# A change to a kernel

A Trainium2 kernel in raw Bass for eight cores. Each change is traced through the code before it is run; then its result is given, and at the end why.

## The inputs

From the reference program:

~~~python
kernel_name = 'mk_adj_resnorm_d1_adj_r2_5cf552'
_drawn_inputs = setup_inputs
def setup_inputs(seed: int=0):
    np.random.seed(seed)
    _w = jnp.asarray
    def _rec_inputs():
        import jax
        import jax.numpy as jnp
        _gk = jax.random.key(seed)
        x = 7.22e-05 + 1 * jax.random.normal(jax.random.fold_in(_gk, 1), (8, 1024, 512), jnp.float32)
        _a = jax.random.bernoulli(jax.random.fold_in(_gk, 2), 0.00390625, (1024, 1024))
        _a = jnp.logical_or(_a, jnp.eye(1024, dtype=bool))
        _af = _a.astype(jnp.float32)
        adj = _af
        return (x, adj)
    x, adj = _rec_inputs()
    def _L0_gnn_setup():
        import jax, jax.numpy as jnp
        import numpy as np
        EPS = 1e-08
        def _row_stochastic_causal(A, causal_mask):
            A = A * causal_mask
            deg = jnp.maximum(A.sum(axis=-1, keepdims=True), EPS)
            return A / deg
        key = jax.random.key(seed)
        k = jax.random.split(key, 5)
        B, N, D = (4, 1024, 512)
        s = 1.0 / np.sqrt(D)
        h = jax.random.normal(k[0], (B, N, D), dtype=jnp.float32)
        W_lang = jax.random.normal(k[1], (D, D), dtype=jnp.float32) * s
        W_grav = jax.random.normal(k[2], (D, D), dtype=jnp.float32) * s
        W_V = jax.random.normal(k[3], (D, D), dtype=jnp.float32) * s
        W_O = jax.random.normal(k[4], (D, D), dtype=jnp.float32) * s
        causal_mask = jnp.tril(jnp.ones((N, N), dtype=jnp.float32))
        gate_logit = jnp.zeros((), jnp.float32)
        log_sigma = jnp.zeros((), jnp.float32)
        return {'h': h, 'causal_mask': causal_mask, 'W_lang': W_lang, 'W_grav': W_grav, 'W_V': W_V, 'W_O': W_O, 'gate_logit': gate_logit, 'log_sigma': log_sigma}
    _L0_gnn_all = _L0_gnn_setup()
    _L0_gnn_in = {k: v for k, v in _L0_gnn_all.items() if k in ('W_lang', 'W_grav', 'W_V', 'W_O', 'gate_logit', 'log_sigma')}
    del _L0_gnn_all
    return {'x': x, 'adj': adj, 'L0_gnn_W_lang': _L0_gnn_in['W_lang'], 'L0_gnn_W_grav': _L0_gnn_in['W_grav'], 'L0_gnn_W_V': _L0_gnn_in['W_V'], 'L0_gnn_W_O': _L0_gnn_in['W_O'], 'L0_gnn_gate_logit': _L0_gnn_in['gate_logit'], 'L0_gnn_log_sigma': _L0_gnn_in['log_sigma']}
def setup_inputs(seed=0):
    import zlib
    import numpy as np
    out = dict(_drawn_inputs(seed))
    spreads = {}
    factors = {}
    for name, (base, spread) in spreads.items():
        noise = np.random.default_rng([zlib.crc32(name.encode()), seed]).standard_normal(out[name].shape)
        drawn = base * np.exp(spread * noise) if base else spread * noise
        out[name] = jnp.asarray(drawn.astype(out[name].dtype))
    for name, factor in factors.items():
        out[name] = (out[name] * factor).astype(out[name].dtype)
    return out
~~~

## The kernel

This version passes the check below. Parts that the changes do not touch are left out, as marked.

~~~python
from contextlib import ExitStack
import concourse.bass as bass
from concourse import mybir
P = 128
F32 = mybir.dt.float32
F16 = mybir.dt.float16
U32 = mybir.dt.uint32
ALU = mybir.AluOpType
ACT = mybir.ActivationFunctionType
AX_X = mybir.AxisListType.X
CORES = 8
EPS = 1e-8
LN_EPS = 1e-5
K_SCALE = 2.0 ** 13
TOP = 4.0
EXPONENT = 0x7F800000
BANK = 512
BANKS = 8
DMA = 16
WARM_UP = 12
HI, LO = 0, 1
L, G = 0, 1
WL, WG, WV, WO, WVO = range(5)
def program(nc, x, xT, adj, WlT, Wg_blocks, Wv, WoT, gate_logit, log_sigma, y):
    N, D = x.shape
    NT = N // P
    DC = D // P
    HALVES = N // BANK
    UPPER = NT * (NT - 1) // 2
    DIAG = 2 * UPPER
    row_base = [sum(NT - 1 - r for r in range(i)) for i in range(NT)]
    HALF = NT // 2
# ... lines 33 to 40 left out
    SETUP = len(setup_jobs)
    RAW = DC
    G_FROM = 2 * DC
    ZS = 4 * DC
    def zs_to(n):
        return min(n + 1, ZS)
    SETUP_BANKS = 7
    TOP_BANK = 7
# ... lines 49 to 54 left out
    LAST = NT - 1
    GRAM_BANKS = (2, 0)
    turn_jobs = [(i, j, min(j + BANK // P, NT)) for i in range(LAST) for j in range(i + 1, NT, BANK // P)]
    turns_of = [[n for n, job in enumerate(turn_jobs) if job[0] == i] for i in range(NT)]
    def late_turns(i):
        return turns_of[i - 1][1:] if i > 0 else []
    def turns_to(i):
        return sum(len(turns) for turns in turns_of[:i + 1])
    V_FIRST = 3
    v_before_turn = [(3,), (5,)] + [()] * (NT - 2)
    v_around_turn = [(4,), (6,), (7,)] + [()] * (NT - 3)
    KT_SLOTS = 4
    out_in_row = [()] * 3 + [(0,), (1,), (2,), (3,), (4,)]
    residual_in_row = [()] * 4 + [(0,), (1,), (2,), (3,)]
    normalise_in_row = [()] * 5 + [(0,), (1,), (2,)]
    out_banks = [4, 5] * (NT // 2)
    def rest(in_row):
        return range(in_row[LAST][-1] + 1, NT)
    with ExitStack() as ctx:
        def sb(name, shape, dt=F32):
            return ctx.enter_context(nc.sbuf_tensor(name, shape, dt))
        def signal(name):
            return ctx.enter_context(nc.semaphore(name))
        banks = ctx.enter_context(nc.psum_tensor("banks", [P, BANKS, BANK], F32))
        gram = [banks[:, b:b + 2, :].rearrange("p b n -> p (b n)") for b in GRAM_BANKS]
        proj = [banks[:, 4, :], banks[:, 5, :]]
        row_ps = [banks[:, 6, :], banks[:, 7, :]]
        turn_ps = banks[:, 6, :]
        deg_ps = banks[:, 7, 0:2 * P]
        spread_ps = banks[:, 7, 2 * P:4 * P]
        mask = sb("mask", [P, NT * NT, P])
        wl = sb("wl", [P, 2, DC, D], F16)
        wg = sb("wg", [P, 2, DC, D], F16)
        wvo = sb("wvo", [P, 2, DC, D], F16)
        ident = sb("ident", [P, P])
        xT32 = sb("xT32", [P, HALVES, DC, BANK])
        xs = sb("xs", [P, 2, DC, N], F16)
        z = [sb("zl", [P, 2, DC, N], F16), sb("zg", [P, 2, DC, N], F16)]
        vo = sb("vo", [P, 2, NT, D], F16)
        low_l = sb("low_l", [P, HALF * NT + HALF * HALF, P])
        low_g_late = sb("low_g_late", [P, HALF * HALF, P])
        acc = [sb("acc_l", [P, LAST, P]), sb("acc_g", [P, LAST, P])]
        rn_b = sb("rn_b", [P, N])
        nsq_b = sb("nsq_b", [P, N])
        rmask = sb("rmask", [P, N - P])
        a_row = sb("a_row", [P, 2, N - P])
        e_row = sb("e_row", [P, 2, N - P])
        coef_b = sb("coef_b", [P, 2, 2, P])
        wpart = sb("wpart", [P, 3, DC])
        wmax = sb("wmax", [P, 5])
        wtop = sb("wtop", [P, 5])
        wscale = sb("wscale", [P, 5])
        wtmp = sb("wtmp", [P, 6])
        xpart = sb("xpart", [P, len(x_pieces)])
        xmax = sb("xmax", [P, 1])
        xtop = sb("xtop", [P, 1])
        sx = sb("sx", [P, 1])
        xtmp = sb("xtmp", [P, 1])
        fraw = sb("fraw", [P, 1])
        gate = sb("gate", [P, 1])
        lsig = sb("lsig", [P, 1])
        gtmp = sb("gtmp", [P, 4])
        fixed = sb("fixed", [P, 4])
        bc = sb("bc", [P, 8])
        sq = sb("sq", [P, 2, NT])
        norm = sb("norm", [P, NT])
        rn = sb("rn", [P, NT])
        nsq = sb("nsq", [P, NT])
        half = sb("half", [P, NT])
        mhalf = sb("mhalf", [P, 1])
        low_deg = sb("low_deg", [P, NT, 2])
        row_deg = sb("row_deg", [P, NT, 2])
        weight = sb("weight", [P, NT, 2])
        dinv = sb("dinv", [P, NT, 2])
        coef = sb("coef", [P, NT, 2])
        stats = sb("stats", [P, NT, 2, 6])
        mv = sb("mv", [P, NT, 2])
        lnp = sb("lnp", [P, NT, 3])
        x_loaded = [signal(f"x_piece{n}_loaded") for n in range(len(x_pieces))]
        wl_loaded = [signal(f"wl{c}_loaded") for c in range(DC)]
        w_loaded = {n: [signal(f"w{n}_half{h}_loaded") for h in range(2)] for n in (WG, WV, WO)}
        scalars_loaded = signal("scalars_loaded")
        mask_loaded = signal("mask_loaded")
        rows_loaded = signal("rows_loaded")
        y_stored = signal("y_stored")
        proj_ready = signal("proj_ready")
        top_spread = signal("top_spread")
        gram_ready = [signal("gram_l_ready"), signal("gram_g_ready")]
        spread_ready = signal("spread_ready")
        turn_ready = signal("turn_ready")
        deg_ready = signal("deg_ready")
        coef_spread = signal("coef_spread")
        out_ready = signal("out_ready")
        x_hi = [signal(f"x_half{h}_hi") for h in range(HALVES)]
# ... lines 149 to 152 left out
        e_scaled = signal("e_scaled")
        coef_b_ready = signal("coef_b_ready")
        turn_hi = signal("turn_hi")
        low_hi = signal("low_hi")
# ... lines 157 to 167 left out
        row_g_ready = signal("row_g_ready")
        coef_ready = signal("coef_ready")
        low_l_scaled = signal("low_l_scaled")
        low_added = signal("low_added")
        k_formed = signal("k_formed")
# ... lines 173 to 193 left out
        def flat(t, axes):
            return t[:].rearrange(axes)
# ... lines 196 to 198 left out
        def low_row(k, i):
            if i < HALF:
                return low_blocks[k][0][:, i * NT + i + 1:(i + 1) * NT, :]
            i -= HALF
            return low_blocks[k][1][:, i * HALF + i + 1:(i + 1) * HALF, :]
        def low_columns(k, i):
            runs = [(slice(0, min(i + 1, HALF)), low_blocks[k][0][:, i:min(i, HALF - 1) * NT + i + 1:NT, :])]
            if i >= HALF:
                runs.append((slice(HALF, i + 1),
                             low_blocks[k][1][:, i - HALF:(i - HALF) * HALF + i - HALF + 1:HALF, :]))
            return runs
        def low_diagonal(k):
            return [(slice(0, HALF), low_blocks[k][0][:, 0:(HALF - 1) * (NT + 1) + 1:NT + 1, :]),
                    (slice(HALF, NT), low_blocks[k][1][:, 0:HALF * HALF:HALF + 1, :])]
        def mask_up(i):
            return mask[:, row_base[i]:row_base[i] + LAST - i, :]
        def mask_low(i):
            return mask[:, UPPER + row_base[i]:UPPER + row_base[i] + LAST - i, :]
        def tiles(row):
            return row.rearrange("p (t q) -> p t q", q=P)
        def gram_cols(i):
            if i < HALF:
                return slice((i + 1) * P, N)
            start = (i + 1) % 2 * BANK
            return slice(start, start + (LAST - i) * P)
# ... lines 224 to 227 left out
        def in_parts(t):
            return t.rearrange("p (h c e) -> p h c e", h=2, c=DC)
# ... lines 230 to 235 left out
        def kt_part(i, part, columns):
            return kt[i % KT_SLOTS][:, part, columns, :]
        last_in_bank = [max(n for n in range(SETUP) if n % SETUP_BANKS == b) for b in range(SETUP_BANKS)]
        def setup_bank(n):
            return banks[:, n % SETUP_BANKS, :]
        def z_part(k, part, c, h):
            return z[k][:, part, c, halves[h]]
        def top_ps(column):
            return banks[:, TOP_BANK, column * P:(column + 1) * P]
# ... lines 245 to 249 left out
        def _(sp):
            for c in range(DC):
                sp.dma_start(w32[WL][:, c, :], WlT[c * P:(c + 1) * P, :]).then_inc(wl_loaded[c], DMA)
            sp.wait_ge(x_loaded[-2], DMA)
            for n, src in ((WG, Wg_blocks.rearrange("c p d e -> p c (d e)")),
                           (WV, Wv.rearrange("(c p) e -> p c e", p=P)), (WO, WoT.rearrange("(c p) e -> p c e", p=P))):
                for h in range(2):
                    chunks = slice(h * DC // 2, (h + 1) * DC // 2)
                    sp.dma_start(w32[n][:, chunks, :], src[:, chunks, :]).then_inc(w_loaded[n][h], DMA)
            sp.dma_start(gate[:], gate_logit.broadcast_to([P, 1])).then_inc(scalars_loaded, DMA)
            sp.dma_start(lsig[:], log_sigma.broadcast_to([P, 1])).then_inc(scalars_loaded, DMA)
            sp.dma_start(mask[:], adj).then_inc(mask_loaded, DMA)
            sp.wait_ge(proj_ready, SETUP + NT)
            sp.dma_start(rows, x.rearrange("(t p) d -> p t d", p=P)).then_inc(rows_loaded, DMA)
            for i in range(LAST):
                sp.wait_ge(y_ready, i + 1)
                sp.dma_start(y_rows[i], rows[:, i, :]).then_inc(y_stored, DMA)
            for n, cols in enumerate(halves_of_d):
                sp.wait_ge(y_half_ready, n + 1)
                sp.dma_start(y_rows[LAST][:, cols], rows[:, LAST, cols]).then_inc(y_stored, DMA)
            sp.wait_ge(y_stored, DMA * (NT + 1))
        @block.tensor
        def _(pe):
            def three_passes(out, left, right, done, x_half=None, w_part=None, right_part=None, between=None):
                passes = [(c, a, b) for a, b in ((HI, HI), (HI, LO), (LO, HI)) for c in range(DC)]
                if x_half is not None:
                    passes = [(c, a, b) for c in range(DC) for a, b in ((HI, HI), (LO, HI), (HI, LO))]
                for n, (c, a, b) in enumerate(passes):
                    if x_half is not None and a == HI:
                        pe.wait_ge((x_hi, x_lo)[b][x_half], c + 1)
                    if w_part is not None and (a, b) == (HI, HI) and c == 0:
                        pe.wait_ge(w_hi, w_part + 1)
                    if w_part is not None and (a, b) == (LO, HI) and c == 0:
                        pe.wait_ge(w_lo, w_part - DC + 1)
                    if right_part is not None and n in (0, DC):
                        pe.wait_ge((w_hi, w_lo)[n // DC], right_part + 1 - (n // DC) * DC)
                    if between is not None:
                        between(n, len(passes))
                    last = nc.tensor.matmul(out, left(a, c), right(b, c), start=(n == 0), stop=(n == len(passes) - 1))
                if done is not None:
                    last.then_inc(done, 1)
            def bank_free(n):
                if setup_jobs[n][0] != "wvo":
                    pe.wait_ge(proj_drained, zs_to(n))
                else:
                    pe.wait_ge(proj_hi, n + 1)
            def v_job(t, between=None):
                if t < 2:
                    bank_free(last_in_bank[4 + t])
                else:
                    pe.wait_ge(proj_drained, ZS + t - 1)
                three_passes(proj[t % 2], lambda a, d: xs[:, a, d, t * P:(t + 1) * P],
                             lambda a, d: wvo[:, a, d, :], proj_ready, right_part=pieces_of[WVO][0] if t == 0 else None,
                             between=between)
            def spread(n, column, ready):
                pe.wait_ge(ready, 1)
                if n > 0:
                    pe.wait_ge(spread_read, HALVES * n)
                for h in range(HALVES):
                    for t in range(BANK // P):
                        col = column[:, h * BANK // P + t:h * BANK // P + t + 1]
                        last = nc.tensor.transpose(row_ps[h][:, t * P:(t + 1) * P], col.broadcast_to([P, P]), ident[:])
                    last.then_inc(spread_ready, 1)
            def gram_passes(pieces, tokens, k):
                for c in range(DC):
                    for n, (l, r) in enumerate(((HI, HI), (HI, LO), (LO, HI))):
                        for place, others in pieces:
                            last = nc.tensor.matmul(gram[k][:, place], z[k][:, l, c, tokens], z[k][:, r, c, others],
                                                    start=(c == 0 and n == 0), stop=(c == DC - 1 and n == 2))
                return last
            def diagonal(k):
                for b in range(HALVES):
                    bank_free(last_in_bank[GRAM_BANKS[k] + b])
                for t in range(NT):
                    if k == G and t == NT - 2:
                        spread_top("wvo")
                    cols = slice(t * P, (t + 1) * P)
                    last = gram_passes([(cols, cols)], cols, k)
                last.then_inc(gram_ready[k], 1)
            def gram_row(i, k):
                pe.wait_ge(gram_drained[k], i + 1 if i < HALF else i)
                place = gram_cols(i)
                pieces = [(max(place.start, h * BANK), min(place.stop, (h + 1) * BANK)) for h in range(HALVES)]
                shift = (i + 1) * P - place.start
                gram_passes([(slice(a, e), slice(a + shift, e + shift)) for a, e in pieces if a < e],
                            slice(i * P, (i + 1) * P), k).then_inc(gram_ready[k], 1)
            def degrees(i):
                if i == 0:
                    pe.wait_ge(low_l_ready, 1)
                    pe.wait_ge(low_g_ready, 1)
                    pe.wait_ge(spread_read, 2 * HALVES)
                else:
                    for k in (L, G):
                        pe.wait_ge(acc_ready[k], i)
                    pe.wait_ge(coef_b_ready, i)
                for k in (L, G):
                    tile = acc[k][:, i - 1, :] if i > 0 else low_blocks[k][0][:, 0, :]
                    last = nc.tensor.transpose(deg_ps[:, k * P:(k + 1) * P], tile, ident[:])
                last.then_inc(deg_ready, 1)
            def spread_coef(i):
                pe.wait_ge(coef_ready, i + 1)
                for k in (L, G):
                    last = nc.tensor.transpose(spread_ps[:, k * P:(k + 1) * P],
                                               coef[:, i, k:k + 1].broadcast_to([P, P]), ident[:])
                last.then_inc(coef_spread, 1)
            def turn(n):
                i, start, end = turn_jobs[n]
                pe.wait_ge(k_formed, i + 1)
                if n > 0:
                    pe.wait_ge(turn_drained, n)
                else:
                    pe.wait_ge(spread_read, 2 * HALVES)
                for j in range(start, end):
                    last = nc.tensor.transpose(turn_ps[:, (j - start) * P:(j - start + 1) * P],
                                               a_row[:, i % 2, (j - i - 1) * P:(j - i) * P], ident[:])
                last.then_inc(turn_ready, 1)
            def out_product(i, out, cols, between=None):
                left = kt[i % KT_SLOTS]
                passes = [(j, a, b) for a, b in ((HI, HI), (HI, LO), (LO, HI)) for j in range(NT)]
                for n, (j, a, b) in enumerate(passes):
# ... lines 370 to 372 left out
                    if n == 2 * NT:
                        pe.wait_ge(turn_drained, turns_to(i))
                        pe.wait_ge(low_lo, i + 1)
                    if between is not None:
                        between(n, len(passes))
                    last = nc.tensor.matmul(out, left[:, a, j, :], vo[:, b, j, cols],
                                            start=(n == 0), stop=(n == len(passes) - 1))
                last.then_inc(out_ready, 1)
            def out_row(i, between=None):
                pe.wait_ge(proj_drained, ZS + NT)
                before = [r for r in range(i) if out_banks[r] == out_banks[i]]
                if before:
                    pe.wait_ge(out_drained, before[-1] + 1)
                if i < LAST:
                    out_product(i, banks[:, out_banks[i], :], slice(0, D), between)
                else:
                    pe.wait_ge(gram_drained[G], NT)
                    for part in range(2):
                        out_product(i, last_out[part][:, 0:D // 2], halves_of_d[part])
            def left_first_half():
                for d in range(DC):
                    pe.wait_ge(wl_loaded[d], DMA)
                    pe.wait_ge(x_loaded[d], DMA)
                    for c in range(DC):
                        last = nc.tensor.matmul(setup_bank(c), w32[WL][:, d, c * P:(c + 1) * P], xT32[:, 0, d, :],
                                                start=(d == 0), stop=(d == DC - 1))
                        if d == DC - 1:
# ... lines 400 to 404 left out
            def left_second_half():
                for d in range(DC):
                    for n, (a, b) in enumerate(((HI, HI), (LO, HI), (HI, LO))):
# ... lines 408 to 411 left out
                        for c in range(DC):
                            if (d, n) == (0, 0) and RAW + c >= SETUP_BANKS:
                                bank_free(RAW + c - SETUP_BANKS)
                            last = nc.tensor.matmul(setup_bank(RAW + c), wl[:, a, d, c * P:(c + 1) * P],
                                                    xs[:, b, d, halves[1]], start=(d == 0 and n == 0),
                                                    stop=(d == DC - 1 and n == 2))
# ... lines 418 to 421 left out
            def z_job(n, k, c, h):
                x_half = h if n == G_FROM + DC else None
                w_part = pieces_of[WG][c // 2] if n < G_FROM + DC else None
                three_passes(setup_bank(n), lambda a, d: wg[:, a, c, d * P:(d + 1) * P],
                             lambda a, d: xs[:, a, d, halves[h]], proj_ready, x_half=x_half, w_part=w_part)
            maxima_of = {"l": wmax[:, WL:WL + 1], "x": xmax[:], "g": wmax[:, WG:WG + 1], "vo": wmax[:, WV:WO + 1],
                         "wvo": wmax[:, WVO:WVO + 1]}
            def spread_top(name):
                maxima = maxima_of[name]
                pe.wait_ge(top_found, tops[name])
                for column in range(maxima.shape[1]):
                    last = nc.tensor.transpose(top_ps(column), maxima[:, column:column + 1].broadcast_to([P, P]), ident[:])
                last.then_inc(top_spread, 1)
# ... lines 435 to 461 left out
                def turning(n, passes):
                    if n == passes // 2:
                        spread_coef(i)
                    if n == 3 * passes // 4:
                        for first in turns_of[i][:1]:
                            turn(first)
# ... lines 468 to 483 left out
        def _(act):
            for n, (h, c0, c1) in enumerate(x_pieces):
                nc.scalar.dma_start(xT32[:, h, c0:c1, :], xT[h, :, c0:c1, :]).then_inc(x_loaded[n], DMA)
            def split_x(h, c):
                scale = sx[:] if h == 1 else 1.0
                nc.scalar.activation(xs[:, HI, c, halves[h]], xT32[:, h, c, :], ACT.Identity,
                                     scale=scale).then_inc(x_hi[h], 1)
            def split_w(piece):
                n, c0, c1 = w_pieces[piece]
                nc.scalar.activation(w_split[n][:, HI, c0:c1, :], w32[n][:, c0:c1, :], ACT.Identity,
                                     scale=wscale[:, n:n + 1]).then_inc(w_hi, 1)
            def z_hi(n, job):
                act.wait_ge(proj_ready, n + 1)
                if n < RAW:
                    last = nc.scalar.activation(z_part(job[0], HI, *job[1:]), setup_bank(n), ACT.Identity, scale=fraw[:])
                else:
                    last = nc.scalar.copy(z_part(job[0], HI, *job[1:]), setup_bank(n))
                last.then_inc(proj_hi, 1)
            act.wait_ge(scale_ready, scales["l"])
# ... lines 503 to 505 left out
            for n, (what, job) in enumerate(setup_jobs):
                if n < RAW:
                    split_x(1, n)
                if what == "wvo":
                    act.wait_ge(proj_ready, n + 1)
                    nc.scalar.copy(w32[WVO][:, job, :], setup_bank(n)).then_inc(proj_hi, 1)
                else:
                    z_hi(n, job)
# ... lines 514 to 526 left out
            def v_hi(t):
                act.wait_ge(proj_ready, SETUP + t + 1)
                nc.scalar.copy(vo[:, HI, t, :], proj[t % 2]).then_inc(proj_hi, 1)
            def diagonal_exponents():
                act.wait_ge(gram_drained[G], 1)
                for _, run in low_diagonal(G):
                    last = nc.scalar.activation(run, run, ACT.Exp, scale=bc[:, 3:4])
                last.then_inc(exp_done, 1)
            def exponent(i):
                act.wait_ge(gram_drained[G], i + 2)
                part = e_row[:, i % 2, 0:(LAST - i) * P]
                nc.scalar.activation(part, part, ACT.Exp, scale=bc[:, 3:4]).then_inc(exp_done, 1)
            def scale_exponent(i):
                act.wait_ge(coef_ready, i + 1)
                part = e_row[:, i % 2, 0:(LAST - i) * P]
                nc.scalar.activation(part, part, ACT.Identity, scale=coef[:, i, G:G + 1]).then_inc(e_scaled, 1)
            def copy_coef(i):
                act.wait_ge(coef_spread, i + 1)
                if i >= 2:
                    act.wait_ge(low_added, i - 1)
                nc.scalar.copy(coef_b[:, i % 2].rearrange("p k q -> p (k q)"), spread_ps).then_inc(coef_b_ready, 1)
            def slot_free(i):
                if i >= KT_SLOTS:
                    act.wait_ge(out_ready, i - KT_SLOTS + 1)
            def turned(n):
                i, start, end = turn_jobs[n]
                slot_free(i)
                act.wait_ge(turn_ready, n + 1)
                nc.scalar.copy(kt_part(i, HI, slice(start, end)),
                               tiles(turn_ps[:, 0:(end - start) * P])).then_inc(turn_hi, 1)
            def low_column(i):
                slot_free(i)
                act.wait_ge(low_added, i + 1)
                for columns, run in low_columns(L, i):
                    last = nc.scalar.copy(kt_part(i, HI, columns), run)
                last.then_inc(low_hi, 1)
            def normalise(i):
                act.wait_ge(ln_ready, i + 1)
                nc.scalar.activation(rows[:, i, :], rows[:, i, :], ACT.Identity, scale=lnp[:, i, 1:2],
                                     bias=lnp[:, i, 2:3]).then_inc(y_ready, 1)
# ... lines 567 to 595 left out
        def _(dve):
            links = [0]
            def link(ins):
                links[0] += 1
                ins.then_inc(vec_link, 1)
                dve.wait_ge(vec_link, links[0])
            def scale_from(out, top, tmp):
                link(nc.vector.tensor_scalar(tmp, top, 1e-30, 1.0 / TOP, ALU.max, ALU.mult))
                link(nc.vector.tensor_scalar(tmp.bitcast(U32), tmp.bitcast(U32), EXPONENT, None, ALU.bitwise_and))
                return nc.vector.reciprocal(out, tmp)
            def top_of(out, in_):
                return nc.vector.tensor_reduce(out, in_, AX_X, ALU.max, apply_absolute_value=True)
            def highest(out, parts):
                nc.vector.tensor_reduce(out, parts, AX_X, ALU.max).then_inc(top_found, 1)
            def shared_top(name, out):
                dve.wait_ge(top_spread, tops[name])
                for column in range(out.shape[1]):
                    last = nc.vector.tensor_reduce(out[:, column:column + 1], top_ps(column), AX_X, ALU.max)
                link(last)
            def x_top_piece(n):
                h, c0, c1 = x_pieces[n]
                dve.wait_ge(x_loaded[n], DMA)
                return top_of(xpart[:, n:n + 1], xT32[:, h, c0:c1, :].rearrange("p c n -> p (c n)"))
            def w_top(n):
                for h in range(2):
                    last = w_top_half(n, h)
                return last
            def w_top_half(n, h):
                dve.wait_ge(w_loaded[n][h], DMA)
                return top_of(wpart[:, n % 3, h:h + 1],
                              w32[n][:, h * DC // 2:(h + 1) * DC // 2, :].rearrange("p c e -> p (c e)"))
            def w_scale(name, n0, n1):
                cols = slice(n0, n1)
                shared_top(name, wtop[:, cols])
                scale_from(wscale[:, cols], wtop[:, cols], wtmp[:, cols]).then_inc(scale_ready, 1)
                dve.wait_ge(scale_ready, scales[name])
            def split_w(piece):
                dve.wait_ge(w_hi, piece + 1)
                n, c0, c1 = w_pieces[piece]
                nc.vector.scalar_tensor_tensor(w_split[n][:, LO, c0:c1, :], w32[n][:, c0:c1, :], wscale[:, n:n + 1],
                                               w_split[n][:, HI, c0:c1, :], ALU.mult, ALU.subtract).then_inc(w_lo, 1)
            def z_lo(n, job):
                dve.wait_ge(proj_hi, n + 1)
                lo, hi = z_part(job[0], LO, *job[1:]), z_part(job[0], HI, *job[1:])
                if n < RAW:
                    last = nc.vector.scalar_tensor_tensor(lo, setup_bank(n), fraw[:], hi, ALU.mult, ALU.subtract)
                else:
                    last = nc.vector.tensor_tensor(lo, setup_bank(n), hi, ALU.subtract)
                last.then_inc(proj_drained, 1)
            def split_x(c):
                dve.wait_ge(x_hi[1], c + 1)
                nc.vector.scalar_tensor_tensor(xs[:, LO, c, halves[1]], xT32[:, 1, c, :], sx[:], xs[:, HI, c, halves[1]],
                                               ALU.mult, ALU.subtract).then_inc(x_lo[1], 1)
# ... lines 649 to 704 left out
            def factors():
                link(nc.vector.tensor_scalar(wtmp[:, 5:6], wscale[:, WVO:WVO + 1], wscale[:, WV:WV + 1],
                                             wscale[:, WO:WO + 1], ALU.mult, ALU.mult))
                nc.vector.tensor_tensor(bc[:, 0:1], sx[:], wscale[:, WL:WL + 1], ALU.mult)
                nc.vector.tensor_tensor(bc[:, 1:2], sx[:], wscale[:, WG:WG + 1], ALU.mult)
                link(nc.vector.tensor_tensor(bc[:, 2:3], sx[:], wtmp[:, 5:6], ALU.mult))
                nc.vector.tensor_scalar(bc[:, 5:6], bc[:, 0:1], EPS, None, ALU.mult)
                link(nc.vector.reciprocal(bc[:, 6:8], bc[:, 1:3]))
                nc.vector.tensor_scalar(bc[:, 4:5], bc[:, 7:8], 1.0 / K_SCALE, None, ALU.mult)
                link(nc.vector.tensor_scalar(bc[:, 3:4], bc[:, 6:7], bc[:, 6:7], gtmp[:, 3:4], ALU.mult, ALU.mult))
            def squares(k, scratch):
                dve.wait_ge(gram_ready[k], 1)
                prod = tiles(scratch[:].rearrange("p s n -> p (s n)")[:, 0:N])
                eye = ident[:].unsqueeze(1).broadcast_to([P, NT, P])
                link(nc.vector.tensor_tensor(prod, tiles(gram[k]), eye, ALU.mult))
                return nc.vector.tensor_reduce(sq[:, k, :], prod, AX_X, ALU.add)
            def unspread(n, to):
                for h in range(HALVES):
                    dve.wait_ge(spread_ready, HALVES * n + h + 1)
                    nc.vector.tensor_copy(to[:, h * BANK:(h + 1) * BANK], row_ps[h]).then_inc(spread_read, 1)
            def v_lo(t):
                dve.wait_ge(proj_hi, SETUP + t + 1)
                nc.vector.tensor_tensor(vo[:, LO, t, :], proj[t % 2], vo[:, HI, t, :],
                                        ALU.subtract).then_inc(proj_drained, 1)
            def low_l_diagonal():
                for t, run in low_diagonal(L):
                    last = nc.vector.scalar_tensor_tensor(run, tiles(gram[L])[:, t, :], 0.0,
                                                          mask[:, DIAG + t.start:DIAG + t.stop, :], ALU.max, ALU.mult)
                last.then_inc(gram_drained[L], 1)
            def diagonal_distances():
                for t, run in low_diagonal(G):
                    for n in range(HALF):
                        i = t.start + n
                        last = nc.vector.scalar_tensor_tensor(run[:, n, :], gram[G][:, i * P:(i + 1) * P], nsq[:, i:i + 1],
                                                              nsq_b[:, i * P:(i + 1) * P], ALU.add, ALU.add)
                last.then_inc(gram_drained[G], 1)
            def low_g_diagonal():
                dve.wait_ge(exp_done, 1)
                for t, run in low_diagonal(G):
                    last = nc.vector.scalar_tensor_tensor(run, run, 1.0, mask[:, DIAG + t.start:DIAG + t.stop, :],
                                                          ALU.min, ALU.mult)
                last.then_inc(low_g_ready, 1)
            def distances(i):
                dve.wait_ge(gram_ready[G], i + 2)
                nc.vector.scalar_tensor_tensor(e_row[:, i % 2, 0:(LAST - i) * P], gram[G][:, gram_cols(i)], nsq[:, i:i + 1],
                                               nsq_b[:, (i + 1) * P:], ALU.add, ALU.add).then_inc(gram_drained[G], 1)
            def mask_g(i):
                dve.wait_ge(exp_done, i + 2)
                row = tiles(e_row[:, i % 2, 0:(LAST - i) * P])
                nc.vector.scalar_tensor_tensor(low_row(G, i), row, 1.0, mask_low(i), ALU.min,
                                               ALU.mult).then_inc(low_g_ready, 1)
                nc.vector.scalar_tensor_tensor(row, row, 1.0, mask_up(i), ALU.min, ALU.mult,
                                               accum_out=row_deg[:, i, G:G + 1]).then_inc(row_g_ready, 1)
            def mask_l(i):
                dve.wait_ge(gram_ready[L], i + 2)
                dve.wait_ge(rmask_ready, i + 1)
                row = tiles(gram[L][:, gram_cols(i)])
                nc.vector.scalar_tensor_tensor(tiles(a_row[:, i % 2, 0:(LAST - i) * P]), row, 0.0,
                                               tiles(rmask[:, 0:(LAST - i) * P]), ALU.max, ALU.mult,
                                               accum_out=row_deg[:, i, L:L + 1])
                nc.vector.scalar_tensor_tensor(low_row(L, i), row, 0.0, mask_low(i), ALU.max,
                                               ALU.mult).then_inc(gram_drained[L], 1)
            def coefficients(i):
                if i < LAST:
                    dve.wait_ge(gram_drained[L], i + 2)
                    dve.wait_ge(row_g_ready, i + 1)
                dve.wait_ge(deg_ready, i + 1)
                link(nc.vector.tensor_reduce(low_deg[:, i, :], tiles(deg_ps), AX_X, ALU.add))
                nc.vector.tensor_scalar(dinv[:, i, L:L + 1], low_deg[:, i, L:L + 1], row_deg[:, i, L:L + 1], rn[:, i:i + 1],
                                        ALU.add, ALU.mult)
                link(nc.vector.tensor_scalar(dinv[:, i, G:G + 1], low_deg[:, i, G:G + 1], row_deg[:, i, G:G + 1], None,
                                             ALU.add))
                link(nc.vector.tensor_scalar(dinv[:, i, :], dinv[:, i, :], EPS, None, ALU.max))
                link(nc.vector.reciprocal(dinv[:, i, :], dinv[:, i, :]))
                nc.vector.tensor_tensor(coef[:, i, :], dinv[:, i, :], weight[:, i, :], ALU.mult).then_inc(coef_ready, 1)
            def form_k(i):
                dve.wait_ge(e_scaled, i + 1)
                part = slice(0, (LAST - i) * P)
                nc.vector.scalar_tensor_tensor(a_row[:, i % 2, part], a_row[:, i % 2, part], coef[:, i, L:L + 1],
                                               e_row[:, i % 2, part], ALU.mult, ALU.add).then_inc(k_formed, 1)
            def turned(n):
                i, start, end = turn_jobs[n]
                dve.wait_ge(turn_hi, n + 1)
                nc.vector.tensor_tensor(kt_part(i, LO, slice(start, end)), tiles(turn_ps[:, 0:(end - start) * P]),
                                        kt_part(i, HI, slice(start, end)), ALU.subtract).then_inc(turn_drained, 1)
            def scale_low(i):
                dve.wait_ge(low_l_ready, i + 1)
                dve.wait_ge(coef_b_ready, i + 1)
                for t, run in low_columns(L, i):
                    factor = coef_b[:, i % 2, L, :].unsqueeze(1).broadcast_to([P, t.stop - t.start, P])
                    last = nc.vector.tensor_tensor(run, run, factor, ALU.mult)
                last.then_inc(low_l_scaled, 1)
            def add_low(i):
                dve.wait_ge(low_l_scaled, i + 1)
                dve.wait_ge(low_g_scaled, i + 1)
                for (_, run), (_, other) in zip(low_columns(L, i), low_columns(G, i)):
                    last = nc.vector.tensor_tensor(run, run, other, ALU.add)
                last.then_inc(low_added, 1)
            def residual(i):
                parts = [(banks[:, out_banks[i], :], slice(0, D))]
                if i == LAST:
                    parts = [(last_out[n][:, 0:D // 2], halves_of_d[n]) for n in range(2)]
                if i == 0:
                    dve.wait_ge(rows_loaded, DMA)
                for n, (src, cols) in enumerate(parts):
                    dve.wait_ge(out_ready, i + n + 1)
                    nc.vector.scalar_tensor_tensor(rows[:, i, cols], src, bc[:, 4:5], rows[:, i, cols],
                                                   ALU.mult, ALU.add).then_inc(out_drained, 1)
                    dve.wait_ge(out_drained, i + n + 1)
                    last = nc.vector.bn_stats(stats[:, i, n, :], rows[:, i, cols])
                link(last)
                moments = stats[:, i, 0:len(parts), :].rearrange("p n s -> p (n s)")
                nc.vector.bn_aggr(mv[:, i, :], moments).then_inc(mv_ready, 1)
            dve.wait_ge(mask_ready, 1)
            factors()
            link(squares(G, e_row))
            nc.vector.tensor_scalar(nsq[:], sq[:, G, :], -0.5, None, ALU.mult).then_inc(nsq_ready, 1)
            dve.wait_ge(nsq_ready, 1)
            split_w(pieces_of[WVO][0])
            squares(L, a_row).then_inc(sq_ready, 1)
            low_l_diagonal()
            unspread(0, nsq_b)
            dve.wait_ge(spread_read, HALVES)
            v_lo(0)
            diagonal_distances()
            dve.wait_ge(norm_ready, 1)
            link(nc.vector.tensor_scalar(norm[:], norm[:], bc[:, 5:6], None, ALU.max))
            nc.vector.reciprocal(rn[:], norm[:]).then_inc(rn_ready, 1)
            dve.wait_ge(rn_ready, 1)
            nc.vector.tensor_scalar(weight[:, :, L], rn[:], fixed[:, 0:1], None, ALU.mult)
            nc.vector.tensor_copy(weight[:, :, G], fixed[:, 1:2].broadcast_to([P, NT]))
            v_lo(1)
            low_g_diagonal()
            v_lo(2)
            distances(0)
            unspread(1, rn_b)
            mask_g(0)
            for i in range(NT):
                if i < LAST:
                    mask_l(i)
                coefficients(i)
                for n in late_turns(i):
                    turned(n)
                for r in residual_in_row[i][:1]:
                    residual(r)
                if i + 1 < LAST:
                    distances(i + 1)
                if i < LAST:
                    form_k(i)
# ... lines 854 to 859 left out
                for n in turns_of[i][:1]:
                    turned(n)
                scale_low(i)
                for t in v_around_turn[i]:
                    v_lo(t)
                for r in residual_in_row[i][1:]:
                    residual(r)
            add_low(LAST)
            for r in rest(residual_in_row):
                residual(r)
            dve.wait_ge(ln_ready, NT)
            for cols in halves_of_d:
                nc.vector.tensor_scalar(rows[:, LAST, cols], rows[:, LAST, cols], mv[:, LAST, 0:1], lnp[:, LAST, 1:2],
                                        ALU.subtract, ALU.mult).then_inc(y_half_ready, 1)
        @block.gpsimd
        def _(pool):
            nc.gpsimd.memset(ident[:], 0.0).then_inc(ident_zero, 1)
            nc.gpsimd.memset(half[:], 0.5)
            nc.gpsimd.memset(row_deg[:, LAST, :], 0.0)
            nc.gpsimd.memset(mhalf[:], -0.5).then_inc(halves_ready, 1)
            pool.wait_ge(ident_zero, 1)
            nc.gpsimd.affine_select(out=ident[:], in_=ident[:], compare_op=ALU.not_equal, fill=1.0, base=0,
                                    pattern=[[-1, P]], channel_multiplier=1).then_inc(ident_ready, 1)
            pool.wait_ge(scale_ready, scales["l"])
            for c in range(DC):
                nc.gpsimd.tensor_scalar(w32[WVO][:, c, :], w32[WL][:, c, :], wscale[:, WL:WL + 1], 1.0, ALU.mult,
                                        ALU.mult).then_inc(wl_scaled, 1)
            for c in range(DC):
                pool.wait_ge(wl_scaled, c + 1)
                pool.wait_ge(w_hi, pieces_of[WL][c] + 1)
                nc.gpsimd.tensor_tensor(wl[:, LO, c, :], w32[WVO][:, c, :], wl[:, HI, c, :],
                                        ALU.subtract).then_inc(wl_lo, 1)
            pool.wait_ge(proj_ready, RAW)
            pool.wait_ge(scale_ready, scales["x"])
            for c in range(DC):
                nc.gpsimd.tensor_scalar(xT32[:, 0, c, :], xT32[:, 0, c, :], sx[:], 1.0, ALU.mult,
                                        ALU.mult).then_inc(x_scaled, 1)
            for c in range(DC):
                pool.wait_ge(x_scaled, c + 1)
                pool.wait_ge(x_hi[0], c + 1)
                nc.gpsimd.tensor_tensor(xs[:, LO, c, halves[0]], xT32[:, 0, c, :], xs[:, HI, c, halves[0]],
                                        ALU.subtract).then_inc(x_lo[0], 1)
            pool.wait_ge(mask_loaded, DMA)
            for t in range(NT):
                tile = mask[:, DIAG + t, :]
                last = nc.gpsimd.affine_select(out=tile, in_=tile, compare_op=ALU.not_equal, fill=0.0, base=0,
                                               pattern=[[-1, P]], channel_multiplier=1)
            last.then_inc(mask_ready, 1)
            def masked_norms(i):
                pool.wait_ge(gram_drained[L], i + 1)
                row = slice(0, (LAST - i) * P)
                nc.gpsimd.tensor_tensor(rmask[:, row], mask_up(i).rearrange("p t q -> p (t q)"), rn_b[:, (i + 1) * P:],
                                        ALU.mult).then_inc(rmask_ready, 1)
            def low_l_norms(i):
                pool.wait_ge(gram_drained[L], i + 2)
                row = low_row(L, i)
                nc.gpsimd.tensor_scalar(row, row, rn[:, i:i + 1], 1.0, ALU.mult, ALU.mult).then_inc(low_l_ready, 1)
            def accumulate(i, k):
                pool.wait_ge((low_l_ready, low_g_ready)[k], i + 2)
                if i == 0:
                    for t, run in low_diagonal(k):
                        cols = slice(max(t.start, 1), t.stop)
                        last = nc.gpsimd.tensor_tensor(acc[k][:, cols.start - 1:cols.stop - 1, :],
                                                       low_blocks[k][0][:, cols, :], run[:, cols.start - t.start:, :], ALU.add)
                else:
                    pool.wait_ge(acc_ready[k], i)
                    last = nc.gpsimd.tensor_tensor(acc[k][:, i:, :], acc[k][:, i:, :], low_row(k, i), ALU.add)
                last.then_inc(acc_ready[k], 1)
            def scale_low(i):
                pool.wait_ge(coef_b_ready, i + 1)
                for t, run in low_columns(G, i):
                    factor = coef_b[:, i % 2, G, :].unsqueeze(1).broadcast_to([P, t.stop - t.start, P])
                    last = nc.gpsimd.tensor_tensor(run, run, factor, ALU.mult)
                last.then_inc(low_g_scaled, 1)
            def split_low(i):
                pool.wait_ge(low_hi, i + 1)
                for columns, run in low_columns(L, i):
                    last = nc.gpsimd.tensor_tensor(kt_part(i, LO, columns), run, kt_part(i, HI, columns), ALU.subtract)
                last.then_inc(low_lo, 1)
            def layer_norm(i):
                pool.wait_ge(mv_ready, i + 1)
                nc.gpsimd.tensor_scalar(lnp[:, i, 0:1], mv[:, i, 1:2], LN_EPS, 1.0, ALU.add,
                                        ALU.mult).then_inc(pool_link, 1)
                pool.wait_ge(pool_link, 2 * i + 1)
                power = nc.gpsimd.tensor_tensor(lnp[:, i, 1:2], lnp[:, i, 0:1], mhalf[:], ALU.pow)
                if i == LAST:
                    power.then_inc(ln_ready, 1)
                else:
                    power.then_inc(pool_link, 1)
                    pool.wait_ge(pool_link, 2 * i + 2)
                    nc.gpsimd.tensor_scalar(lnp[:, i, 2:3], mv[:, i, 0:1], lnp[:, i, 1:2], -1.0, ALU.mult,
                                            ALU.mult).then_inc(ln_ready, 1)
            pool.wait_ge(halves_ready, 1)
            pool.wait_ge(mask_ready, 1)
            pool.wait_ge(sq_ready, 1)
            nc.gpsimd.tensor_tensor(norm[:], sq[:, L, :], half[:], ALU.pow).then_inc(norm_ready, 1)
            pool.wait_ge(gram_drained[L], 1)
            pool.wait_ge(rn_ready, 1)
            for t, run in low_diagonal(L):
                last = nc.gpsimd.tensor_tensor(run, run, rn[:, t].unsqueeze(2).broadcast_to([P, HALF, P]), ALU.mult)
            last.then_inc(low_l_ready, 1)
            pool.wait_ge(spread_read, 2 * HALVES)
# ... lines 962 to 979 left out
def kernel(x, adj, L0_gnn_W_lang, L0_gnn_W_grav, L0_gnn_W_V, L0_gnn_W_O, L0_gnn_gate_logit, L0_gnn_log_sigma):
# ... lines 981 to 984 left out
    B, N, D = x.shape
    assert B == CORES
    def blocks(w):
        return np.ascontiguousarray(np.asarray(w).reshape(D // P, P, D // P, P).transpose(0, 3, 2, 1))
    NT = N // P
    tiles = np.asarray(adj).reshape(NT, P, NT, P).transpose(0, 2, 1, 3)
    pairs = [(i, j) for i in range(NT) for j in range(i + 1, NT)]
    adj_tiles = np.ascontiguousarray(np.stack(
        [tiles[i, j] for i, j in pairs] + [tiles[j, i].T for i, j in pairs] + [tiles[i, i].T for i in range(NT)], axis=1))
    shared = {
        "adj": adj_tiles,
# ... lines 996 to 1008 left out
    args = [nc.dram_tensor(n, a.shape, mybir.dt.from_np(a.dtype), kind="ExternalInput").ap()
            for n, a in per_core[0].items()]
    y = nc.dram_tensor("y", (N, D), F32, kind="ExternalOutput").ap()
# ... lines 1012 to 1015 left out
~~~

## The check

Each version is built for the chip and then run in the instruction-level simulator with its race detector on. The run must end, and the outputs must be finite and agree with the reference within bounds. A version can fail by a data race, a semaphore race, a deadlock, NaN or inf, wrong values, a read of memory that it has not written, or a refusal by the build. The simulator fills memory that was never written with NaN and refuses most reads of bytes that still belong to an earlier tile. The race detector takes semaphore waits and drains, with what follows from them, as order. Queue order serves between TensorE's matmuls and transposes, except in the row-tile case below; on another engine it does not order a compute instruction's write after an earlier compute instruction's read, whatever the distance. It also counts as data races, when nothing orders them, two engines on one PSUM bank and 32-partition quadrant, reads included; two matmuls from different row tiles of one tiling mode into one bank and quadrant; and two Pool instructions in which different Q7 cores both read or both write the same 16 partitions, the cores being counted from each operand's start partition. A wait on an engine's compute instruction covers its earlier compute instructions. Most reads of SBUF or PSUM bytes last written under another tensor's name are refused, padding included.

## Change 1, to the kernel above

~~~diff
--- before.py
+++ after.py
@@ -80,7 +80,8 @@
         proj = [banks[:, 4, :], banks[:, 5, :]]
         row_ps = [banks[:, 6, :], banks[:, 7, :]]
         turn_ps = banks[:, 6, :]
-        deg_ps = banks[:, 7, 0:2 * P]
+        deg_ps = banks[:, 7, 0:2]
+        dinv_ps = banks[:, 7, 2:4]
         spread_ps = banks[:, 7, 2 * P:4 * P]
         mask = sb("mask", [P, NT * NT, P])
         wl = sb("wl", [P, 2, DC, D], F16)
@@ -99,7 +100,7 @@
         rmask = sb("rmask", [P, N - P])
         a_row = sb("a_row", [P, 2, N - P])
         e_row = sb("e_row", [P, 2, N - P])
-        coef_b = sb("coef_b", [P, 2, 2, P])
+        coef_b = sb("coef_b", [P, 2, P])
         wpart = sb("wpart", [P, 3, DC])
         wmax = sb("wmax", [P, 5])
         wtop = sb("wtop", [P, 5])
@@ -122,10 +123,10 @@
         nsq = sb("nsq", [P, NT])
         half = sb("half", [P, NT])
         mhalf = sb("mhalf", [P, 1])
-        low_deg = sb("low_deg", [P, NT, 2])
         row_deg = sb("row_deg", [P, NT, 2])
-        weight = sb("weight", [P, NT, 2])
-        dinv = sb("dinv", [P, NT, 2])
+        floor = sb("floor", [P, NT, 2])
+        total = sb("total", [P, NT, 2])
+        ones = sb("ones", [P, 1])
         coef = sb("coef", [P, NT, 2])
         stats = sb("stats", [P, NT, 2, 6])
         mv = sb("mv", [P, NT, 2])
@@ -344,10 +345,12 @@
                     pe.wait_ge(coef_b_ready, i)
                 for k in (L, G):
                     tile = acc[k][:, i - 1, :] if i > 0 else low_blocks[k][0][:, 0, :]
-                    last = nc.tensor.transpose(deg_ps[:, k * P:(k + 1) * P], tile, ident[:])
+                    last = nc.tensor.matmul(deg_ps[:, k:k + 1], tile, ones[:], start=True, stop=True)
                 last.then_inc(deg_ready, 1)
             def spread_coef(i):
                 pe.wait_ge(coef_ready, i + 1)
+                if i > 0:
+                    pe.wait_ge(low_l_scaled, i)
                 for k in (L, G):
                     last = nc.tensor.transpose(spread_ps[:, k * P:(k + 1) * P],
                                                coef[:, i, k:k + 1].broadcast_to([P, P]), ident[:])
@@ -544,7 +547,7 @@
                 act.wait_ge(coef_spread, i + 1)
                 if i >= 2:
                     act.wait_ge(low_added, i - 1)
-                nc.scalar.copy(coef_b[:, i % 2].rearrange("p k q -> p (k q)"), spread_ps).then_inc(coef_b_ready, 1)
+                nc.scalar.copy(coef_b[:, i % 2, :], spread_ps[:, G * P:(G + 1) * P]).then_inc(coef_b_ready, 1)
             def slot_free(i):
                 if i >= KT_SLOTS:
                     act.wait_ge(out_ready, i - KT_SLOTS + 1)
@@ -769,14 +772,12 @@
                     dve.wait_ge(gram_drained[L], i + 2)
                     dve.wait_ge(row_g_ready, i + 1)
                 dve.wait_ge(deg_ready, i + 1)
-                link(nc.vector.tensor_reduce(low_deg[:, i, :], tiles(deg_ps), AX_X, ALU.add))
-                nc.vector.tensor_scalar(dinv[:, i, L:L + 1], low_deg[:, i, L:L + 1], row_deg[:, i, L:L + 1], rn[:, i:i + 1],
-                                        ALU.add, ALU.mult)
-                link(nc.vector.tensor_scalar(dinv[:, i, G:G + 1], low_deg[:, i, G:G + 1], row_deg[:, i, G:G + 1], None,
-                                             ALU.add))
-                link(nc.vector.tensor_scalar(dinv[:, i, :], dinv[:, i, :], EPS, None, ALU.max))
-                link(nc.vector.reciprocal(dinv[:, i, :], dinv[:, i, :]))
-                nc.vector.tensor_tensor(coef[:, i, :], dinv[:, i, :], weight[:, i, :], ALU.mult).then_inc(coef_ready, 1)
+                for k in (L, G):
+                    last = nc.vector.tensor_scalar(total[:, i, k:k + 1], deg_ps[:, k:k + 1], row_deg[:, i, k:k + 1],
+                                                   floor[:, i, k:k + 1], ALU.add, ALU.max)
+                link(last)
+                link(nc.vector.reciprocal(dinv_ps, total[:, i, :]))
+                nc.vector.tensor_tensor(coef[:, i, :], dinv_ps, fixed[:, 0:2], ALU.mult).then_inc(coef_ready, 1)
             def form_k(i):
                 dve.wait_ge(e_scaled, i + 1)
                 part = slice(0, (LAST - i) * P)
@@ -789,9 +790,9 @@
                                         kt_part(i, HI, slice(start, end)), ALU.subtract).then_inc(turn_drained, 1)
             def scale_low(i):
                 dve.wait_ge(low_l_ready, i + 1)
-                dve.wait_ge(coef_b_ready, i + 1)
+                dve.wait_ge(coef_spread, i + 1)
                 for t, run in low_columns(L, i):
-                    factor = coef_b[:, i % 2, L, :].unsqueeze(1).broadcast_to([P, t.stop - t.start, P])
+                    factor = spread_ps[:, L * P:(L + 1) * P].unsqueeze(1).broadcast_to([P, t.stop - t.start, P])
                     last = nc.vector.tensor_tensor(run, run, factor, ALU.mult)
                 last.then_inc(low_l_scaled, 1)
             def add_low(i):
@@ -831,8 +832,7 @@
             link(nc.vector.tensor_scalar(norm[:], norm[:], bc[:, 5:6], None, ALU.max))
             nc.vector.reciprocal(rn[:], norm[:]).then_inc(rn_ready, 1)
             dve.wait_ge(rn_ready, 1)
-            nc.vector.tensor_scalar(weight[:, :, L], rn[:], fixed[:, 0:1], None, ALU.mult)
-            nc.vector.tensor_copy(weight[:, :, G], fixed[:, 1:2].broadcast_to([P, NT]))
+            nc.vector.tensor_scalar(floor[:, :, L], norm[:], EPS, None, ALU.mult)
             v_lo(1)
             low_g_diagonal()
             v_lo(2)
@@ -875,6 +875,8 @@
         def _(pool):
             nc.gpsimd.memset(ident[:], 0.0).then_inc(ident_zero, 1)
             nc.gpsimd.memset(half[:], 0.5)
+            nc.gpsimd.memset(ones[:], 1.0)
+            nc.gpsimd.memset(floor[:], EPS)
             nc.gpsimd.memset(row_deg[:, LAST, :], 0.0)
             nc.gpsimd.memset(mhalf[:], -0.5).then_inc(halves_ready, 1)
             pool.wait_ge(ident_zero, 1)
@@ -928,7 +930,7 @@
             def scale_low(i):
                 pool.wait_ge(coef_b_ready, i + 1)
                 for t, run in low_columns(G, i):
-                    factor = coef_b[:, i % 2, G, :].unsqueeze(1).broadcast_to([P, t.stop - t.start, P])
+                    factor = coef_b[:, i % 2, :].unsqueeze(1).broadcast_to([P, t.stop - t.start, P])
                     last = nc.gpsimd.tensor_tensor(run, run, factor, ALU.mult)
                 last.then_inc(low_g_scaled, 1)
             def split_low(i):
~~~

### Trace

1. The hunks in order:
   - `deg_ps` shrinks to columns 0:2 of bank 7, `dinv_ps` takes columns 2:4, and `spread_ps` stays at 256:512.
   - `coef_b` loses its L/G axis.
   - `low_deg`, `weight` and `dinv` go; `floor`, `total` and `ones` arrive.
   - `degrees` uses one-column matmuls against `ones`.
   - `spread_coef(i)` adds a wait for `low_l_scaled >= i`.
   - `copy_coef` copies only the G half of `spread_ps`.
   - `coefficients` is rewritten with a PSUM reciprocal.
   - DVE `scale_low` waits on `coef_spread` instead of `coef_b_ready` and reads the L half of `spread_ps`.
   - The `weight` writes become one `floor` write.
   - Pool gains two memsets, and Pool `scale_low` indexes the smaller `coef_b`.

2. Arithmetic of the degrees. Previously `transpose(tile)` followed by an X reduction gave, for output partition p, the sum over k of `tile[k, p]`. Now `matmul(deg_ps[:, k:k + 1], tile, ones[:], start=True, stop=True)` computes `tile.T @ ones`, which is the same sum. Does the G matmul's `start=True` spoil the L column? The Trainium skill says, on the PSUM page, that the first-matmul flag clears written bits over the bank and not data. L is already a finished sum, so it stays.

3. Arithmetic of the coefficient. The old L form was `rn*f0 / max(deg*rn, EPS)`. The new one is `f0 / max(deg, EPS*norm)`, with `norm` floored before `rn = 1/norm`. Multiplying numerator and denominator by `norm` shows these equal. For G, `floor` is `EPS` and the factor is `fixed[:, 1:2]`, as before. For i = 7, `row_deg[:, LAST, :]` is still zeroed. Values agree.

4. First writes of the new names. `ones` and `floor` are memset before `mhalf`, whose increment is `halves_ready`. PE `degrees(0)` waits on `low_l_ready >= 1`, a later Pool instruction, which covers the `ones` memset. The DVE write of `floor[:, :, L]` follows `dve.wait_ge(norm_ready, 1)`, also a later Pool instruction. Is `floor` complete when `coefficients(0)` reads it on the same engine? Later DVE instructions increment semaphores that DVE's own path depends on: `low_g_ready` after `low_g_diagonal` is needed by `degrees(0)`, whose `deg_ready` DVE waits for. That closes it.

5. Operand legality. `reciprocal(dinv_ps, total[:, i, :])` writes fp32 to PSUM, a 4-byte dtype. The following `tensor_tensor` has one PSUM input, `dinv_ps`, and one SBUF input. `scale_low` has `run` in SBUF and its factor in PSUM, again one PSUM input. Pool still reads only `coef_b`. The link after the totals and the link after the reciprocal order those three stages. No refusal appears here.

6. Bank 7 inside one row. `degrees(i)` increments `deg_ready`, DVE waits for `i + 1`, and reads and writes bank 7. PE `spread_coef(i)` then waits for `coef_ready >= i + 1`, after the last `dinv_ps` read. This part is ordered.

7. Bank 7 between rows: does anything hold PE `degrees(i)` until DVE `scale_low(i - 1)` has stopped reading `spread_ps`? Before the change that DVE instruction read `coef_b` in SBUF, so `coef_b_ready` was sufficient. Now its reader holds bank 7 until `low_l_scaled` reaches i. The waits printed in `degrees(i)` for i > 0 are `acc_ready[k] >= i` and `coef_b_ready >= i`.

8. Following those for i = 1. `acc_ready[L] >= 1` comes from `accumulate(0, L)`, which needs `low_l_ready >= 2`, hence `low_l_norms(0)`, hence `gram_drained[L] >= 2`, incremented by `mask_l(0)`. On DVE, `mask_l(0)` stands before `coefficients(0)`, well before `scale_low(0)`. `acc_ready[G] >= 1` needs `low_g_ready >= 2`, from `mask_g(0)`, also earlier. `coef_b_ready >= 1` comes from ACT `copy_coef(0)`, which waits on `coef_spread >= 1` and nothing from DVE's `scale_low(0)`. So none of the three covers the read. The new `low_l_scaled` wait sits in `spread_coef`, which is downstream of `degrees` for the same row: `coef_ready` depends on `deg_ready`. It comes too late to protect the degree write. The columns differ, 0:2 against 256:384, but bank and quadrants are the same.

9. A middle trip, i = 4: `acc_ready >= 4` leads back to `mask_l(3)` and `mask_g(3)`, both before `scale_low(3)`; `coef_b_ready >= 4` is ACT only. The PE row loop is left out, so an earlier PE wait might cover some rows. For example a `v_job` wait on `proj_drained` could cover a `v_lo` standing after `scale_low`. From row 3 on `v_around_turn` is empty, so that help ends.

10. Second pair: ACT `copy_coef(i)` and DVE `scale_low(i)` both wait only for `coef_spread >= i + 1`, then both read bank 7. The Trainium skill states on the PSUM page that ScalarE-read with VectorE-read on one bank and quadrant collides too. For i < 7, DVE first runs `turned(turns_of[i][0])`, waiting on `turn_hi`. If ACT's left-out loop places `copy_coef(i)` before that turn, the wait covers the copy.

11. The last trip, i = 7: `turn_jobs` has rows 0 to 6 only, so `turns_of[7]` is empty; `late_turns(7)` is `turns_of[6][1:]`, empty as well. `v_around_turn[7]` is empty. `residual(3)` waits on `out_ready` from PE. `scale_low(7)` then waits on `low_l_ready >= 8`, Pool's `low_l_norms(6)`, and on `coef_spread >= 8`. ACT `copy_coef(7)` waits on `coef_spread >= 8` and `low_added >= 6`; the latter is DVE's `add_low(5)`, before `scale_low(7)` by necessity of the count. Neither reader waits for the other. `add_low(LAST)` waits for `low_g_scaled >= 8`, but stands after the read. The six left-out DVE lines are not known, yet no printed wait orders this pair.

12. Buffer reuse: `coef_b[:, i % 2]` keeps the `low_added >= i - 1` wait, so Pool's reader two rows back has finished. `spread_coef(i)` overwriting `spread_ps` is covered for DVE by `low_l_scaled >= i` and for ACT by the `coef_b_ready >= i` in `degrees(i)`. These close, and no cycle arises, since `scale_low(i - 1)` does not depend on `spread_coef(i)`.

13. Weighing: values, first writes and legality hold. Two bank 7 pairs lost the order that `coef_b` in SBUF had supplied. Plainest is the ACT and DVE read pair at i = 7; next is PE `degrees(i)` against DVE `scale_low(i - 1)`. The forecast is a data race reported as a PSUM bank conflict on bank 7. The remaining doubt is a covering wait in the left-out loops.

Verdict before the run: it fails with a data race (chance of passing: 10 in 100).

### Result

The version failed with a data race.

~~~text
PsumBankConflict: PSUM bank conflict (core 0): PE WRITE(banks) and the earlier DVE READ(banks) both use PSUM bank 7, partitions 0-31, and nothing orders them: the earlier instruction is DVE instruction #131 and engine PE is only synchronized with DVE instructions through #130.
Prior Instruction I-1804 : DVE TensorTensor wait:S[coef_spread]>=1 out=[dt.float32@low_l_set:[[6144, 128], [1, 128]]] in=[dt.float32@low_l_set:[[6144, 128], [1, 128]], dt.float32@banks_set+3840:[[4096, 128], [1, 128]]] op=AluOpType.mult  update:S[low_l_scaled]++1
Current Instruction I-780 :  PE Matmult wait:S[coef_b_ready]>=1 out=[dt.float32@banks_set+3584:[[4096, 128], [1, 1]]] in=[dt.float32@ones_set:[[1, 128], [1, 1]], dt.float32@acc_l_set:[[896, 128], [1, 128]]] start_tensor_calc=True stop_tensor_calc=True tile_size=(128, 128) tile_position=(0, 0) 
~~~

## Trying a fix

Steps 7 and 8 found it: DVE #131 is `scale_low(0)` reading `banks` at 3840, and the PE write at 3584 is `degrees(1)`. The `low_l_scaled` wait belongs in `degrees`. Steps 10 and 11 name the second pair, cured by `scale_low` waiting for `coef_b_ready`.

~~~diff
--- before.py
+++ after.py
@@ -344,4 +344,5 @@
                         pe.wait_ge(acc_ready[k], i)
                     pe.wait_ge(coef_b_ready, i)
+                    pe.wait_ge(low_l_scaled, i)
                 for k in (L, G):
                     tile = acc[k][:, i - 1, :] if i > 0 else low_blocks[k][0][:, 0, :]
@@ -350,6 +351,4 @@
             def spread_coef(i):
                 pe.wait_ge(coef_ready, i + 1)
-                if i > 0:
-                    pe.wait_ge(low_l_scaled, i)
                 for k in (L, G):
                     last = nc.tensor.transpose(spread_ps[:, k * P:(k + 1) * P],
@@ -791,5 +790,5 @@
             def scale_low(i):
                 dve.wait_ge(low_l_ready, i + 1)
-                dve.wait_ge(coef_spread, i + 1)
+                dve.wait_ge(coef_b_ready, i + 1)
                 for t, run in low_columns(L, i):
                     factor = spread_ps[:, L * P:(L + 1) * P].unsqueeze(1).broadcast_to([P, t.stop - t.start, P])
~~~

`degrees(i)` now starts after `scale_low(i - 1)`, and `scale_low(i)` starts after the ACT copy. `spread_coef(i)` follows `degrees(i)` through `coef_ready`, so its own wait is redundant. The new risk is a deadlock if a left-out PE line puts `degrees(i)` before the first turn of row i - 1 or before a `v_job` that DVE drains ahead of `scale_low(i - 1)`. The likely order avoids both. Chance of passing: 85 in 100.

The patched version passed the check.

The run confirms that moving the `low_l_scaled` wait and changing the wait in DVE `scale_low`, together, close the reported conflict without a deadlock; the patched version was not run on a chip. The patch cures the fault and keeps the PSUM factor. It gives up overlap of `degrees(i)` with `scale_low(i - 1)` and of the two bank 7 readers. The `coef_b_ready` hunk was not run alone. The forecast's "likely order" guessed at left-out PE lines.

## Why change 1 failed

The rule comes from the check: two engines on one PSUM bank and quadrant need an order, reads included, whatever the columns. In the passing kernel DVE `scale_low` read `coef_b` in SBUF, after ACT's copy, so it never held bank 7.

A chip can be harmed too: the Trainium skill's PSUM page says a TensorE write meeting a VectorE read on one bank and quadrant raises `PSUM_COLLISION` and mostly gives the reader wrong data, if they overlap in time.

The trace in hindsight. The forecast was right, by the real cause: steps 7 and 8 decided it.

Step 10 is false in "both wait only for `coef_spread >= i + 1`": DVE also waits `low_l_ready >= i + 1`, and ACT waits `low_added >= i - 1` from i = 2. Step 13's "Plainest is the ACT and DVE read pair at i = 7" misranks: the pair reported comes at i = 1, PE against DVE.

Step 9's `mask_g(3)` is called in a left-out line, but `coefficients(3)` waits `row_g_ready >= 4`, which puts it before `scale_low(3)`. Step 9's "`coef_b_ready >= 4` is ACT only" is too strong: `copy_coef(3)` waits `low_added >= 2`, a DVE count, and `coef_spread >= 4`, which leads back to DVE's `coefficients(3)`; both come before `scale_low(3)`, so its conclusion stands.

The failing result settles that no hidden PE wait covers row 0's read. The message does not settle the ACT/DVE pair at i = 7; the patched version orders it, since DVE `scale_low(7)` waits `coef_b_ready >= 8`, which `copy_coef(7)` gives on completion.

To carry over. When an operand moves from an SBUF copy back to its PSUM source, recheck it against every writer and reader of that bank and quadrant on other engines, at any columns. Where a wait is to order such a pair, it must stand before whichever access is to come second: here before the matmuls in `degrees`, not in `spread_coef`.
